# TensorE schedule of the chunk loop: position of the bond-score matmuls and pacing of the segment-sum matmuls against the next chunk's gathers

A Trainium2 kernel in raw Bass, reviewed for correctness before it was run.

## The reference

~~~python
import numpy as np
import jax
import jax.numpy as jnp
def _softmax(x, axis=-1):
    return jax.nn.softmax(x, axis=axis)
def _gelu(x):
    return jax.nn.gelu(x, approximate=True)
def _silu(x):
    return jax.nn.silu(x)
def _sigmoid(x):
    return jax.nn.sigmoid(x)
def _layernorm(x, axis=-1, eps=1e-05):
    m = jnp.mean(x, axis=axis, keepdims=True)
    v = jnp.var(x, axis=axis, keepdims=True)
    return (x - m) / jnp.sqrt(v + eps)
def _scatter_add(tgt, idx, src, axis=0):
    return tgt.at[idx].add(src)
def _segment_sum(src, seg, n):
    return jax.ops.segment_sum(src, seg, n)
kernel_name = 'mk_gnn_preln_d1_gnn_r8_646952'
def setup_inputs(seed: int=0):
    np.random.seed(seed)
    _w = jnp.asarray
    def _rec_inputs():
        import jax
        import jax.numpy as jnp
        _gk = jax.random.key(seed)
        x = -0.000202 + 1 * jax.random.normal(jax.random.fold_in(_gk, 1), (12500, 64), jnp.float32)
        src = jax.random.randint(jax.random.fold_in(_gk, 2), (200000,), 0, 12500, jnp.int32)
        dst = jax.random.randint(jax.random.fold_in(_gk, 3), (200000,), 0, 12500, jnp.int32)
        _o = jnp.argsort(dst, stable=True)
        src = src[_o]
        dst = dst[_o]
        edge_attr_64 = -8.16379e-05 + 0.999858 * jax.random.normal(jax.random.fold_in(_gk, 12), (200000, 64), jnp.float32)
        return (x, src, dst, edge_attr_64)
    x, src, dst, edge_attr_64 = _rec_inputs()
    def _L0_gnn_setup():
        import jax, jax.numpy as jnp
        import numpy as np
        N_NODES = 12500
        N_EDGES = 200000
        IN_SIZE = 64
        OUT_SIZE = 64
        N_HEADS = 2
        NEG_SLOPE = 0.2
        BN_EPS = 1e-05
        key = jax.random.key(seed)
        ks = jax.random.split(key, 8)
        atom = jax.random.normal(ks[0], (N_NODES, IN_SIZE), dtype=jnp.float32)
        bond = jax.random.normal(ks[1], (N_EDGES, IN_SIZE), dtype=jnp.float32)
        W = jax.random.normal(ks[2], (IN_SIZE, OUT_SIZE * N_HEADS), dtype=jnp.float32) * 0.1
        attn_l = jax.random.normal(ks[3], (N_HEADS, OUT_SIZE), dtype=jnp.float32) * 0.1
        attn_r = jax.random.normal(ks[4], (N_HEADS, OUT_SIZE), dtype=jnp.float32) * 0.1
        bn_gamma = jnp.ones((OUT_SIZE,), dtype=jnp.float32)
        bn_beta = jnp.zeros((OUT_SIZE,), dtype=jnp.float32)
        src = jax.random.randint(ks[5], (N_EDGES,), 0, N_NODES, dtype=jnp.int32)
        dst = jax.random.randint(ks[6], (N_EDGES,), 0, N_NODES, dtype=jnp.int32)
        return {'atom': atom, 'bond': bond, 'W': W, 'attn_l': attn_l, 'attn_r': attn_r, 'bn_gamma': bn_gamma, 'bn_beta': bn_beta, 'src': src, 'dst': dst}
    _L0_gnn_all = _L0_gnn_setup()
    _L0_gnn_in = {k: v for k, v in _L0_gnn_all.items() if k in ('W', 'attn_l', 'attn_r', 'bn_gamma', 'bn_beta')}
    del _L0_gnn_all
    return {'x': x, 'src': src, 'dst': dst, 'edge_attr_64': edge_attr_64, 'L0_gnn_W': _L0_gnn_in['W'], 'L0_gnn_attn_l': _L0_gnn_in['attn_l'], 'L0_gnn_attn_r': _L0_gnn_in['attn_r'], 'L0_gnn_bn_gamma': _L0_gnn_in['bn_gamma'], 'L0_gnn_bn_beta': _L0_gnn_in['bn_beta']}
def reference(x, src, dst, edge_attr_64, L0_gnn_W, L0_gnn_attn_l, L0_gnn_attn_r, L0_gnn_bn_gamma, L0_gnn_bn_beta):
    import jax
    import jax.numpy as jnp
    def _L0_gnn_ref(atom, bond, W, attn_l, attn_r, bn_gamma, bn_beta, src, dst):
        import jax, jax.numpy as jnp
        import numpy as np
        N_NODES = 12500
        N_EDGES = 200000
        IN_SIZE = 64
        OUT_SIZE = 64
        N_HEADS = 2
        NEG_SLOPE = 0.2
        BN_EPS = 1e-05
        N = atom.shape[0]
        H, D = attn_l.shape
        h_edge = ((atom[src] + bond) @ W).reshape(-1, H, D)
        h_node = (atom @ W).reshape(-1, H, D)
        el = jnp.einsum('ehd,hd->eh', h_edge, attn_l)
        er = jnp.einsum('nhd,hd->nh', h_node, attn_r)
        s = el + er[dst]
        s = jnp.where(s > 0, s, NEG_SLOPE * s)
        smax = jax.ops.segment_max(s, dst, num_segments=N)
        ex = jnp.exp(s - smax[dst])
        denom = jax.ops.segment_sum(ex, dst, num_segments=N)
        alpha = ex / denom[dst]
        ft = jax.ops.segment_sum(h_edge * alpha[..., None], dst, num_segments=N)
        h = ft.mean(axis=1)
        mu = h.mean(axis=0)
        var = h.var(axis=0)
        h = (h - mu) / jnp.sqrt(var + BN_EPS) * bn_gamma + bn_beta
        h = jax.nn.relu(h)
        return h
    h = jnp.maximum(_layernorm(x, axis=-1), 0.0)
    x = x + _L0_gnn_ref(h, edge_attr_64, L0_gnn_W, L0_gnn_attn_l, L0_gnn_attn_r, L0_gnn_bn_gamma, L0_gnn_bn_beta, src, dst)
    return x
_drawn_inputs = setup_inputs
def setup_inputs(seed=0):
    import zlib
    import numpy as np
    out = dict(_drawn_inputs(seed))
    spreads = {'L0_gnn_bn_gamma': (1.0, 0.2), 'L0_gnn_bn_beta': (0.0, 0.1)}
    factors = {}
    for name, (base, spread) in spreads.items():
        noise = np.random.default_rng([zlib.crc32(name.encode()), seed]).standard_normal(out[name].shape)
        drawn = base * np.exp(spread * noise) if base else spread * noise
        out[name] = jnp.asarray(drawn.astype(out[name].dtype))
    for name, factor in factors.items():
        out[name] = (out[name] * factor).astype(out[name].dtype)
    return out
~~~

## The kernel before

This version passed the check below.

Parts that the change does not touch are left out, as marked.

~~~python
import concourse.bass as bass
from concourse import mybir
from contextlib import ExitStack
N, E, F, H = 12500, 200000, 64, 2
P = 128
EPP = 2
GROUP = P * EPP
WIN = 32
CG = 16
CT = CG * EPP
NQ = 4
GQ, TQ = CG // NQ, CT // NQ
RAW = 2
LEAD = 5
CHUNK = CG * GROUP
OC = P // CG
NCH = -(-E // CHUNK)
NGR = -(-E // GROUP)
NGP = NCH * CG
RP = 112
RG = NGP // RP
assert RP * RG == NGP
FULL = E // GROUP
TAIL = E - FULL * GROUP
assert FULL + 1 == NGR
FH = F + H
NB4 = 4
NOG = -(-NCH // OC)
OWC = H * OC * NB4
EPAD = NGP * GROUP
NACC = N + WIN
NP_, NB = 125, 100
assert NP_ * NB == N
PS = (0, 112, 125)
EW_ROWS = 12512
F1 = F + 1
BIG = 1.0e37
NEG_SLOPE, LN_EPS, BN_EPS = 0.2, 1e-5, 1e-5
BP = 96
GT = 125
SROW = H + H * (F + 1)
assert E % GT == 0 and N % GT == 0
NR = 2
ZBL = NP_ * NR
NZ = N // ZBL
assert NZ * ZBL == N
LAG = 2
BN6 = 6
PRE = NZ - 6
NH = N // EPP
ROW_BUFS = 4
ROW_FIRST = NCH - 1
BATCH = 16
BATCHES = (3, 2)
ROW_SPAN, ROW_SHARE = 8, 5
COL_G = 12
COL_FIRST = NCH
COL_BUFS = 4
COL_BATCH = 32
COL_BATCHES = (6, 1)
COL_ROUND = sum(COL_BATCHES)
def col_tiles(c):
    if c < COL_FIRST:
        return []
    return [(j, COL_G) for j in range(1 if c % 4 == 1 or c == NCH - 1 else EPP)]
def cols_upto(c):
    return sum(len(col_tiles(i)) for i in range(c + 1))
def col_batches_upto(c):
    n = cols_upto(c) * P // COL_BATCH
    return n - n // COL_ROUND, n // COL_ROUND
def row_tiles(c):
    if c < ROW_FIRST:
        return []
    if c == NCH - 1:
        return [(0, NGR - 1 - c * CG)]
    m = c - ROW_FIRST
    return [(EPP - 1, CG - 1)] if (m + 1) * ROW_SHARE // ROW_SPAN > m * ROW_SHARE // ROW_SPAN else []
ROW_CHUNKS = [c for c in range(NCH) if row_tiles(c)]
def rows_of_tile(c, j, g):
    return min(P, E - (c * CG + g) * GROUP - j * P)
def rows_due(n):
    return sum(rows_of_tile(c, *row_tiles(c)[0]) for c in ROW_CHUNKS[n % ROW_BUFS:n + 1:ROW_BUFS])
ZIN = NZ - 1
def z_upto(c):
    return max(0, min(c - LAG + 1 + 2 * (c == NCH - 1), ZIN))
def gnn_kernel(nc, x, src, dst, ea, w_l, gb_l, src_l, src_q, src_c, dst_l, dst_pad, dst_n, dst_r, base_l, base_q, base_o, ea_t, out):
    f32, i32, u8 = mybir.dt.float32, mybir.dt.int32, mybir.dt.uint8
    ALU, ACT, AX = mybir.AluOpType, mybir.ActivationFunctionType, mybir.AxisListType
    def view(ap, dims, off=0):
        return bass.AP(ap.tensor, ap.offset + off, [list(ap.ap[0])] + [list(d) for d in dims])
    with ExitStack() as ctx:
        def sb(name, shape, dt=f32):
            return ctx.enter_context(nc.sbuf_tensor(name, shape, dt))
        def sem(name):
            return ctx.enter_context(nc.semaphore(name))
        h_tab = nc.dram_tensor("h_tab", (N, FH), f32, kind="Internal").ap()
        er_tab = nc.dram_tensor("er_tab", ((EW_ROWS + WIN) * H,), f32, kind="Internal").ap()
        hT_tab = nc.dram_tensor("hT_tab", (F, N), f32, kind="Internal").ap()
        state_tab = nc.dram_tensor("state_tab", (N, SROW), f32, kind="Internal").ap()
        acc = sb("acc", [P, H, NACC])
        accf = acc[:, :, :].rearrange("p h n -> p (h n)")
        GS, ES, BS = CT * FH, CT * F1, CG // 2 * GROUP
        XR = GS + ES + BS
        work = sb("work", [P, XR + NZ * NR * F])
        assert XR <= NZ * NR * F and (NCH - 1) % 2 == 0 and EPP * NH == N
        gat = [view(work[:, :], [[CG * FH, EPP], [FH, CG], [1, FH]], i * XR) for i in range(2)]
        edge = [view(work[:, :], [[CG * F1, EPP], [F1, CG], [1, F1]], i * XR + GS) for i in range(2)]
        bt = [view(work[:, :], [[GROUP, CG // 2], [1, GROUP]], i * XR + GS + ES) for i in range(2)]
        xres = view(work[:, :], [[NR * F, NZ], [1, NR * F]], XR)
        zT = view(accf, [[NP_, NZ], [1, NP_]])
        Z_IN = NZ - 5
        HALF = F // H
        CP = P - HALF
        hT_cols = view(acc[CP:P, 0, :], [[NACC, H], [1, N]])
        onehot = sb("onehot", [P, CT, WIN])
        scaled = sb("scaled", [P, CT, H, WIN])
        ohT_i = sb("ohT_i", [P, NB4, GROUP], i32)
        ohT = ohT_i[:, :, :].bitcast(f32)
        srcI = sb("srcI", [P, NCH, EPP, CG], i32)
        rel_i = sb("rel_i", [P, NCH, EPP, CG], i32)
        rel = rel_i[:, :, :, :].bitcast(f32)
        er_run = sb("er_run", [P, NOG, WIN, H])
        er_idx = sb("er_idx", [P, NOG], i32)
        er_all = sb("er_all", [P, NOG * OWC])
        er_st = sb("er_st", [P, NB4, H, CG])
        own = sb("own", [P, NB4, CG])
        elh = sb("elh", [P, 2, EPP, H, CG])
        offs = sb("offs", [P, P], i32)
        coffs, coffs_t, coffs_u = (sb(n, [P, EPP * P], i32) for n in ("coffs", "coffs_t", "coffs_u"))
        row_tile = sb("row_tile", [P, ROW_BUFS, FH])
        cols = sb("cols", [P, COL_BUFS, H, P])
        col_w = sb("col_w", [P, H, H, CG])
        raw_mv = sb("raw_mv", [P, 2, EPP, CG])
        ident = sb("ident", [P, P])
        ones = sb("ones", [P, P])
        iota_i = sb("iota_i", [P, WIN], i32)
        part_i = sb("part_i", [P, 1], i32)
        part = sb("part", [P, 1])
        zero1 = sb("zero1", [P, 1])
        wlr = sb("wlr", [P, 2 * H])
        wlr2 = sb("wlr2", [P, EPP * 2 * H])
        wpair = sb("wpair", [P, CG // 2, H, CG])
        wb = sb("wb", [P, H, F])
        flag = sb("flag", [P, 1], i32)[BP:BP + 1]
        flag_n = sb("flag_n", [P, 2])[BP:BP + 1]
        wz = sb("wz", [F1, H, F1])
        gb = sb("gb", [P, 2])
        R2 = H * CG
        s_low = sb("s_low", [R2, GROUP])
        sdif = sb("sdif", [R2, GROUP])
        pT = sb("pT", [R2, GROUP])
        drow_i = sb("drow_i", [R2, GROUP + 2], i32)
        pen = sb("pen", [R2, GROUP + 1])
        pen_first = sb("pen_first", [R2, GROUP])
        pen_last = sb("pen_last", [R2, GROUP])
        lanes = sb("lanes", [P, max(3 * GROUP, NGP)])
        scans = lanes[0:R2, 0:2 * GROUP]
        fw, bw = scans[:, 0:GROUP], scans[:, GROUP:2 * GROUP]
        mx = lanes[0:R2, 2 * GROUP:3 * GROUP]
        bases = lanes[BP:BP + 1, 0:NGP].bitcast(i32)
        TAILC, HEADC, CONNF, LINKF, CONNB, LINKB = range(6)
        ends = sb("ends", [R2, 6, R2])
        rows = sb("rows", [R2, 6, R2])
        tail_in = sb("tail_in", [1, H, CG + 1])
        head_in = sb("head_in", [1, H, CG + 1])
        carry = sb("carry", [R2, 2, R2])
        cin, cout = (carry[0:1, i, :].rearrange("p (h g) -> p h g", h=H) for i in range(2))
        cc = sb("cc", [R2, 2, R2])
        fmax = sb("fmax", [1, H, 1])
        fdif = sb("fdif", [1, H])
        fexp = sb("fexp", [1, H])
        rden = sb("rden", [P, NR, H])
        zw = sb("zw", [P, NR, H, F])
        zn = sb("zn", [P, 2, NR, F])
        stats = sb("stats", [P, NZ * BN6 + 3])
        raw_stats = sb("raw_stats", [P, 2])
        pre = stats[:, PRE * BN6:PRE * BN6 + 3]
        fold = sb("fold", [P, 2, P])
        eps1 = sb("eps1", [P, 1])
        col = sb("col", [P, 9])
        BOTH, MU, AVG, DEV, VAR, STD, SCALE, SHIFT = (slice(a, b) for a, b in ((0, 2), (2, 3), (3, 4), (4, 5), (5, 6), (6, 7),
# ... lines 182 to 184 left out
        GW = GROUP + 1
# ... lines 186 to 214 left out
        CLEAR = [(taken[0], H * NACC), (0, NB * F), (NB * F, 2 * NB * F), (2 * NB * F, taken[0])]
# ... lines 216 to 233 left out
        pt = [ctx.enter_context(nc.psum_tensor(f"pt{i}", [P, 512], f32)) for i in range(2)]
        p_s = ctx.enter_context(nc.psum_tensor("p_s", [P, 512], f32))
        p_m = ctx.enter_context(nc.psum_tensor("p_m", [P, 512], f32))
        p_r = ctx.enter_context(nc.psum_tensor("p_r", [P, 512], f32))
        p_q = ctx.enter_context(nc.psum_tensor("p_q", [P, 512], f32))
        po = [ctx.enter_context(nc.psum_tensor(f"po{i}", [P, 512], f32)) for i in range(2)]
# ... lines 240 to 252 left out
        QS = [(0, 24), (24, 48), (48, 72), (72, 100)]
        TURN = [(0, 2)] + [(b, b + 4) for b in range(2, NZ, 4)]
        assert TURN[-1][1] == NZ
        AFF = [(0, 2), (2, 6), (6, 10), (10, 18), (18, 26), (26, 38), (38, NZ)]
        OUT = [(0, 2), (2, 6), (6, 14), (14, 22), (22, 30), (30, 38), (38, 46), (46, NZ)]
# ... lines 258 to 267 left out
        drow_in = sem("drow_in")
        gat_in = [[sem(f"gat_in{q}_{k}") for k in range(NQ)] for q in range(2)]
        htab_in = sem("htab_in")
        ertab_in = sem("ertab_in")
# ... lines 272 to 383 left out
        SUMS = 2 * (NCH - 1) + len(sums_of(NCH - 1))
        def tiles_of(c, k):
            return [(j, g) for g in range(k * GQ, (k + 1) * GQ) for j in range(EPP)
                    if (c * CG + g) * GROUP + j * P < E
                    and (j, g) not in row_tiles(c) + col_tiles(c)]
        def far_regs(c, o0, o1):
            return nc.values_load_multi_w_load_instructions(
                offs[c:c + 1, o0:o1], engines=[mybir.EngineType.SP], min_val=0, max_val=(N - 1) * FH * 4,
                skip_runtime_bounds_check_because="src and dst hold numbers of nodes")[1]
        col_batches = [(c, j, r0) for c in range(NCH) for j, g in col_tiles(c) for r0 in range(0, P, COL_BATCH)]
        assert len(col_batches) <= COL_ROUND * (NCH - COL_FIRST)
        def col_regs(c, o0, o1, which):
            return nc.values_load_multi_w_load_instructions(
                coffs[c:c + 1, o0:o1], engines=[which], min_val=0, max_val=N - 1,
                skip_runtime_bounds_check_because="src and dst hold numbers of nodes")[1]
        h_bytes = h_tab.rearrange("n f -> (n f)").bitcast(u8)
        def gathers_upto(c, k):
            return sum(len(tiles_of(i, k)) for i in range(c % 2, c + 1, 2))
        def if_flag(eng, which):
# ... lines 403 to 412 left out
        HT = [(i, min(i + 4, NB // EPP)) for i in range(0, NB // EPP, 4)]
        HT_OF = [[n for n, (i, _) in enumerate(HT) if b0 <= i * EPP < b1] for b0, b1 in QS]
# ... lines 415 to 421 left out
        ENG = mybir.EngineType
# ... lines 423 to 425 left out
        def _(sp):
            sp.dma_start(srcI[:, 0:RAW], src_l[:, 0:RAW]).then_inc(src0_in, 16)
            sp.dma_start(srcI[:, RAW:NCH], src_l[:, RAW:NCH]).then_inc(src_in, 16)
            sp.dma_start(drw_i[0:RP], bass.AP(dst_pad.tensor, 1, [[GROUP, RP], [RP * GROUP, RG], [1, GW]])).then_inc(drw_in, 16)
            def load_bond(c):
# ... lines 431 to 467 left out
            assert len(batches) <= sum(BATCHES) * (NCH - ROW_FIRST + 1)
            def load_rows(c, part):
                b0 = sum(BATCHES) * (c - ROW_FIRST + 1) + part * BATCHES[0]
                for n, r0 in batches[b0:b0 + BATCHES[part]]:
                    if n >= ROW_BUFS:
                        sp.wait_ge(e_ok, NQ * (ROW_CHUNKS[n - ROW_BUFS] + 1))
# ... lines 474 to 524 left out
        def _(pool):
# ... lines 526 to 536 left out
            def keep_step(c, at):
                if c >= LEAD:
                    keep_step_late(c, at)
                elif c == RAW + 2:
                    if at == 7:
                        pool.wait_ge(sums_made, 2 * (c - 2))
                    elif at == 16:
                        pool.wait_ge(p_turned, c - 1)
                    elif at == 27:
                        pool.wait_ge(p_turned, c)
                elif c == RAW + 1:
                    if at == 4:
                        pool.wait_ge(scores_made, c - 2)
# ... lines 550 to 553 left out
                    elif at == 27:
                        pool.wait_ge(p_turned, c - 1)
                elif c == RAW:
                    if at == 15:
                        pool.wait_ge(own_turned, 1)
                    elif at == 22:
                        pool.wait_ge(er_added, 1)
                    elif at == 28:
                        pool.wait_ge(e_ok, NQ * RAW)
                elif c == RAW - 1 and 3 <= at <= 24 and at % 3 == 0:
                    pool.wait_ge(hT_ok, len(HT) - (25 - at) // 2)
            def keep_step_late(c, at):
# ... lines 566 to 568 left out
                elif at == (13 if last else 17):
                    pool.wait_ge(p_turned, c - (c == LEAD or last))
                elif last and at == 22:
                    pool.wait_ge(sums_made, 2 * c)
            def gather(c, k):
                q = c % 2
                if c >= 2:
                    pool.wait_ge(e_ok, NQ * (c - 2) + k + 1)
                for n, (j, g) in enumerate(tiles_of(c, k), EPP * GQ * k):
                    keep_step(c, n)
                    row = gat[q][:, j, g, 0:F] if c < RAW else gat[q][:, j, g, :]
                    pool.indirect_dma_start(out=row, out_offset=None, in_=x if c < RAW else h_tab,
                                            in_offset=bass.IndirectOffsetOnAxis(ap=srcI[:, c, j, g:g + 1], axis=0)
                                            ).then_inc(gat_in[q][k], 16)
            pool.wait_ge(src0_in, 16)
            for k in range(NQ):
# ... lines 585 to 596 left out
            pool.wait_ge(htab_in, 32)
            for c in range(RAW, NCH):
                for k in range(NQ):
                    gather(c, k)
# ... lines 601 to 756 left out
                act.wait_ge(y_ok, 1 + [t1 for _, t1 in TURN].index(b1))
                act.dma_start(y_rows[PS[1]:NP_, b0:b1], xres[PS[1]:NP_, b0:b1]).then_inc(out_in, 16)
        @block.tensor
        def _(pe):
            mm = nc.tensor.matmul
            def z_block(b, made, kept):
                before = [a for a in range(b) if z_bank(a) is z_bank(b)]
                if before:
                    pe.wait_ge(kept, before[-1] + 1)
                for r in range(NR):
                    for hd in range(H):
                        c0 = (r * H + hd) * F1
                        m = mm(z_bank(b)[0:NP_, c0:c0 + F1], view(acc[0:F1, hd, 0:1], [[NR, NP_]], b * ZBL + r),
                               wz[:, hd, :], start=True, stop=True)
                m.then_inc(made, 1)
            def z_turn(b, read, turned):
                pe.wait_ge(read, b + 1)
                nc.tensor.transpose(z_turned(b), zn[0:NP_, b % 2].rearrange("p r f -> p (r f)"), ident[0:NP_, 0:NP_]
                                    ).then_inc(turned, 1)
            def er_table():
                for n, (i0, i1) in enumerate(HT):
                    pe.wait_ge(h_ok, 1 + [n in ns for ns in HT_OF].index(True))
                    if n >= 2:
                        pe.wait_ge(hT_ok, n - 1)
                    for i in range(i0, i1):
                        m = nc.tensor.transpose(ht_bank(n)[:, i - i0, :],
                                                xln[0:NP_, EPP * i:EPP * (i + 1), :].rearrange("p b f -> p (b f)"),
                                                ident[0:NP_, 0:NP_])
                    m.then_inc(hT_made, 1)
                    if n:
                        er_of(n - 1)
                er_of(len(HT) - 1)
            def er_of(n):
                pe.wait_ge(hT_ok, n + 1)
                for i in range(*HT[n]):
                    m = mm(p_s[0:NP_, i * EPP * 2 * H:(i + 1) * EPP * 2 * H], hT(n)[:, i - HT[n][0], :], wlr2[:, :],
                           start=True, stop=True)
                m.then_inc(er_rounds, 1)
            pe.wait_ge(ident_ok, 1)
            pe.wait_ge(wr_ok, 1)
            for i in range(H):
                m = mm(wb_ps[:, i * F:(i + 1) * F], wB[:, i, :], ident[0:F, 0:F], start=True, stop=True)
            m.then_inc(wl_turned, 1)
            er_table()
            def turn(c, k):
                n = NQ * c + k
                if k == 0:
                    pe.wait_ge(bt_in[c % 2], 16 * (c // 2 + 1))
                if n >= 2:
                    pe.wait_ge(e_ok, n - 1)
                if k == NQ - 1 and col_tiles(c):
                    pe.wait_ge(cols_ok, col_batches_upto(c)[0])
                    pe.wait_ge(cols_dve_ok, col_batches_upto(c)[1])
                for j in range(EPP):
                    for i in range(2):
                        at = (j * 2 + i) * P
                        m = nc.tensor.transpose(pt[n % 2][:, at:at + P], bt[c % 2][:, 2 * k + i, j * P:(j + 1) * P], ident[:, :])
                        if (j, GQ * k + 2 * i) in col_tiles(c):
                            for h in range(H):
                                m = mm(pt[n % 2][:, at + h * HALF:at + (h + 1) * HALF],
                                       cols[0:HALF, (cols_upto(c - 1) + j) % COL_BUFS, h, :], ident[0:HALF, 0:HALF],
                                       start=False, stop=True, skip_group_check=True)
                m.then_inc(bond_turned, 1)
            def bond_scores(c):
                if c:
                    pe.wait_ge(scores_ok, c)
                for i in range(CG // 2):
                    m = mm(sT_ps, wpair[:, i, :, :].rearrange("p h g -> p (h g)"), bt[c % 2][:, i, :],
                           start=(i == 0), stop=False, skip_group_check=True)
                m.then_inc(bond_scored, 1)
            def col_scores(c):
                for j, g in col_tiles(c):
                    for i in range(H):
                        m = mm(sT_ps[:, j * P:(j + 1) * P], col_w[0:HALF, i, :, :].rearrange("p h g -> p (h g)"),
                               cols[0:HALF, (cols_upto(c - 1) + j) % COL_BUFS, i, :], start=False, stop=False,
                               skip_group_check=True)
                    m.then_inc(cols_read, 1)
            def own_turn():
                pe.wait_ge(own_in, 16 * NOG)
                for q in range(NOG):
                    n, cs = min(P, NGP - q * P), min(OC, NCH - q * OC)
                    for a in range(CG // NB4):
                        for hd in range(H):
                            c0 = q * OWC + hd * OC * NB4
                            m = mm(po[0][a * WIN:(a + 1) * WIN, c0:c0 + cs * NB4], er_run[0:n, q, :, hd],
                                   view(ident[0:n, :], [[CG, cs], [1, NB4]], a * NB4), start=True, stop=True)
                m.then_inc(own_turned, 1)
            def near_scores(c):
                pe.wait_ge(near_ok, c + 1)
                for b in range(NB4):
                    m = mm(sT_ps, er_st[:, b, :, :].rearrange("p h g -> p (h g)"), ohT[:, b, :], start=False, stop=False,
                           skip_group_check=True)
                m.then_inc(er_added, 1)
            def far_scores(c):
                pe.wait_ge(elh_ok, NQ * (c + 1))
                for j in range(EPP):
                    m = mm(sT_ps[:, j * P:(j + 1) * P], elh[:, c % 2, j, :, :].rearrange("p h g -> p (h g)"), ident[:, :],
                           start=False, stop=True, skip_group_check=True)
                m.then_inc(scores_made, 1)
            pe.wait_ge(hT_ok, len(HT))
            turn(0, 0)
            turn(0, 1)
            pe.wait_ge(er_ok, 1)
            bond_scores(0)
            turn(0, 2)
            turn(0, 3)
            pe.wait_ge(odd_ok, 1)
            mm(odd_ps, ones[0:RP, :], odd_n[0:RP, 0:1], start=True, stop=True).then_inc(odd_sum, 1)
            turn(1, 0)
            turn(1, 1)
            own_turn()
            near_scores(0)
            turn(1, 2)
            turn(1, 3)
            def chunk(c):
                new_z = range(z_upto(c - 1), z_upto(c)) if c >= LAG else range(0)
                if c == NCH - 1:
                    pe.wait_ge(sums_added, 2 * c)
                    z_block(NZ - 4, z_made, zT_ok)
                    z_turn(NZ - 5, z_ok, zT_made)
                far_scores(c)
                for b in z_seen(c) if c < NCH - 1 else [NZ - 4]:
                    z_turn(b, z_ok, zT_made)
                if c == NCH - 1:
                    pe.wait_ge(e_ok, NQ * c + NQ - 1)
                    z_block(NZ - 3, z_made, zT_ok)
                    z_block(NZ - 2, z_made, zT_ok)
                if RAW <= c + 1 < NCH:
                    turn(c + 1, 0)
                    turn(c + 1, 1)
                pe.wait_ge(open_exp, c + 1)
                mm(fb_ps, ones[0:1, 0:F1], fexp[:, :], start=True, stop=True).then_inc(open_all, 1)
                pe.wait_ge(p_ok, c + 1)
                for j in range(EPP):
                    m = nc.tensor.transpose(p_e[:, :, j, :], pT[:, j * P:(j + 1) * P], ident[0:R2, 0:R2])
                m.then_inc(p_turned, 1)
                if RAW <= c + 1 < NCH:
                    turn(c + 1, 2)
                if c == NCH - 2:
                    for b in new_z:
                        pe.wait_ge(sums_added, 2 * c)
                        z_block(b, z_made, zT_ok)
                if c == NCH - 1:
                    z_turn(NZ - 3, z_ok, zT_made)
                    pe.wait_ge(zT_ok, NZ - 3)
                pe.wait_ge(e_ok, NQ * (c + 1))
                for i, (g0, g1) in enumerate(sums_of(c)):
                    if g0 == 0 or c == NCH - 1:
                        pe.wait_ge(scaled_ok, c + 1 + i)
                    if c and g0 % 8 == 0:
                        pe.wait_ge(sums_added, 2 * (c - 1) + g0 // 8 + 1)
                    for g in range(g0, g1):
                        bank, w0 = sum_home(c, g)
                        for j in range(EPP):
                            m = mm(bank[0:F1, w0:w0 + H * WIN], edge[c % 2][:, j, g, :],
                                   scaled[:, j * CG + g, :, :].rearrange("p h w -> p (h w)"),
                                   start=(j == 0), stop=(j == EPP - 1))
                    m.then_inc(sums_made, 1)
                if c + 1 < NCH:
                    bond_scores(c + 1)
                    near_scores(c + 1)
                if RAW <= c + 1 < NCH:
                    turn(c + 1, 3)
                    col_scores(c + 1)
                if c < NCH - 2:
                    for b in new_z:
                        pe.wait_ge(sums_added, 2 * c)
                        z_block(b, z_made, zT_ok)
            def closing():
                chunk(NCH - 2)
                chunk(NCH - 1)
                pe.wait_ge(sums_added, SUMS)
                z_block(NZ - 1, z_made, zT_ok)
                z_turn(NZ - 2, z_ok, zT_made)
                z_turn(NZ - 1, z_ok, zT_made)
            for c in range(NCH - 2):
                chunk(c)
            with if_flag(pe, ENG.PE):
                closing()
                with pe.Fori(0, E // GT) as i:
                    pe.wait_ge(q_diag, i + 1)
                    mm(p_s[0:GT, 0:H * GT], ones[0:GT, 0:GT], g_diag.rearrange("p h e -> p (h e)"),
                       start=True, stop=True).then_inc(q_scores, 1)
                    pe.wait_ge(q_terms, i + 1)
                    mm(p_m[0:GT, 0:H * F1], g_same, g_u.rearrange("p h f -> p (h f)"),
                       start=True, stop=True).then_inc(q_sum, 1)
                pe.sem_inc(q_state_turned, 1)
                with pe.Fori(0, N // GT) as b:
                    pe.wait_ge(q_state_in, b * 16 + 16)
                    pe.wait_ge(q_state_ok, b + 1)
                    for hd in range(H):
                        m = mm(p_r[0:F1, hd * GT:(hd + 1) * GT], g_old[:, H + hd * F1:H + (hd + 1) * F1],
                               ident[0:GT, 0:GT], start=True, stop=True)
                    m.then_inc(q_state_turned, 1)
                pe.wait_ge(q_done, 1)
                for b in range(NZ):
                    z_block(b, r_made, r_kept)
                    z_turn(b, r_ok, r_turned)
            with pe.Else():
                closing()
            pe.wait_ge(bn_step, 1)
            mm(p_s[:, 0:2], fold[:, 0, :], col[:, BOTH], start=True, stop=True)
            mm(p_s[:, 2:3], fold[:, 1, :], col[:, 0:1], start=True, stop=True).then_inc(bn_sum, 1)
            for n, (b0, b1) in enumerate(TURN):
                pe.wait_ge(z_normed, 1 + [b0 < a1 for _, a1 in AFF].index(True))
                if n >= len(out_banks):
                    pe.wait_ge(y_ok, n - len(out_banks) + 1)
                for b in range(b0, b1):
                    m = nc.tensor.transpose(out_banks[n % len(out_banks)][0:NP_, (b - b0) * NR * F:(b - b0 + 1) * NR * F],
                                            view(accf, [[NZ, NP_]], b), ident[:, :])
                m.then_inc(z_back, 1)
        @block.vector
        def _(dve):
            v = nc.vector
            done = [v_steps, 0]
            def step(ins):
                done[1] += 1
                ins.then_inc(done[0], 1)
                dve.wait_ge(done[0], done[1])
            def also(ins):
                done[1] += 1
                ins.then_inc(done[0], 1)
            def signal(s):
                dve.sem_inc(s, 1)
            step(v.memset(ones[:, :], 1.0))
            step(v.memset(zero1[:, :], 0.0))
            step(v.memset(zrow[:, :], 0.0))
            step(v.memset(wlr2[:, :], 0.0))
            step(v.memset(wpair[:, :, :, :], 0.0))
            step(v.memset(own[:, :, :], 0.0))
            step(v.memset(row_tile[:, :, :], 0.0))
            step(v.memset(col_w[:, :, :, :], 0.0))
            step(v.memset(ends[:, :, :], 0.0))
            step(v.memset(carry[:, :, :], 0.0))
            for r in range(CG // NB4):
                step(v.memset(view(own[r * WIN:(r + 1) * WIN, 0, :], [[CG + 1, NB4]], r * NB4), 1.0))
            step(v.memset(wz[:, :, :], 0.0))
            step(v.memset(eps1[:, :], BN_EPS))
            step(v.memset(pre[:, 0:1], float(PRE * NP_)))
            step(v.memset(tail_in[:, :, 0:1], -BIG))
            step(v.memset(head_in[:, :, CG:CG + 1], -BIG))
            for q in range(2):
                step(v.memset(edge[q][:, :, :, F:F1], 1.0))
            def rows_of(c, k):
                q, g0, g1 = c % 2, GQ * k, GQ * (k + 1)
                if k < NQ - 1 or not row_tiles(c):
                    return [(gat[q][:, :, g0:g1, :], slice(0, EPP), g0, g1)]
                n = ROW_CHUNKS.index(c) % ROW_BUFS
                if c == NCH - 1:
                    g = row_tiles(c)[0][1]
                    return [(gat[q][:, :, g0:g, :], slice(0, EPP), g0, g),
                            (row_tile[:, n:n + 1, :].unsqueeze(2), slice(0, 1), g, g + 1)]
                return [(gat[q][:, 0:1, g0:g1, :], slice(0, 1), g0, g1),
                        (gat[q][:, 1:2, g0:g1 - 1, :], slice(1, 2), g0, g1 - 1),
                        (row_tile[:, n:n + 1, :].unsqueeze(2), slice(1, 2), g1 - 1, g1)]
            def make_e(c, k):
                q = c % 2
                dve.wait_ge(gat_in[q][k], 16 * gathers_upto(c, k))
                if k == NQ - 1 and row_tiles(c):
                    n = ROW_CHUNKS.index(c)
                    dve.wait_ge(rows_in[n % ROW_BUFS], 16 * rows_due(n))
                for rows_h, js, g0, g1 in rows_of(c, k):
                    copied = v.tensor_copy(elh[:, q, js, :, g0:g1], rows_h[:, :, :, F:FH].rearrange("p j g h -> p j h g"))
                copied.then_inc(elh_ok, 1)
                dve.wait_ge(bond_turned, NQ * c + k + 1)
                turned = pt[k % 2][:, :].rearrange("p (j g f) -> p j g f", j=EPP, g=GQ)
                for rows_h, js, g0, g1 in rows_of(c, k):
                    added = v.tensor_tensor(edge[q][:, js, g0:g1, 0:F], rows_h[:, :, :, 0:F],
                                            turned[:, js, g0 - GQ * k:g1 - GQ * k, :], ALU.add)
                added.then_inc(e_ok, 1)
                fresh = [jg for jg in col_tiles(c + 2) if jg not in col_tiles(c)] if k == NQ - 1 and c + 2 < NCH else []
                if fresh:
                    dve.wait_ge(e_ok, NQ * (c + 1))
                    dve.wait_ge(elh_ok, NQ * (c + 1))
                    for j, g in fresh:
                        step(v.memset(gat[q][:, j, g, :], 0.0))
            per_row = [[CG, EPP], [1, CG], [0, F]]
            def centred(c):
                h = gat[c][:, :, :, 0:F]
                for k in range(NQ):
                    dve.wait_ge(gat_in[c][k], 16 * gathers_upto(c, k))
                step(v.tensor_reduce(g_mean, h, AX.X, ALU.add))
                step(v.tensor_scalar(far_m, g_mean, 1.0 / F, None, ALU.mult))
                step(v.tensor_tensor(h, h, view(far_m, per_row), ALU.subtract))
                signal(raw_centred)
            def normalised(c):
                h = gat[c][:, :, :, 0:F]
                dve.wait_ge(raw_squared, c + 1)
                step(v.tensor_reduce(g_var, prod, AX.X, ALU.add))
                step(v.tensor_scalar(g_var, g_var, 1.0 / F, LN_EPS, ALU.mult, ALU.add))
# ... lines 1047 to 1107 left out
            step(v.tensor_copy(iota, iota_i[:, :]))
            step(v.tensor_copy(part[:, :], part_i[:, :]))
            dve.wait_ge(base_in, 16 * (1 + CG // NB4))
            for a in range(CG // NB4):
                w = slice(a * WIN, (a + 1) * WIN)
                step(v.tensor_scalar(tgt[w], base_4[w].rearrange("p c b -> p (c b)"), part[w], float(-a * WIN),
                                     ALU.add, ALU.add))
            dve.wait_ge(drw_in, 16)
# ... lines 1116 to 1240 left out
            def chunk(c):
# ... lines 1242 to 1247 left out
                else:
                    if c >= RAW:
                        make_e(c, NQ - 1)
                    for b in z_seen(c):
# ... lines 1252 to 1286 left out
                else:
                    also(v.tensor_copy(tail_in[:, :, 0:1], tail_in[:, :, CG:CG + 1]))
                    base += base_regs(c, 4, 8)
                if RAW <= c + 1 < NCH:
                    make_e(c + 1, 0)
                if last:
# ... lines 1293 to 1315 left out
                for b in z_seen(c) if not last else []:
                    z_stat_halves(b)
                if RAW <= c + 1 < NCH - 1:
                    make_e(c + 1, 1)
                if c + 1 < NCH:
# ... lines 1321 to 1328 left out
                for i, (g0, g1) in enumerate(sums_of(c)):
                    dve.wait_ge(sums_made, 2 * c + i + 1)
                    for g in range(g0, g1):
                        at = acc[0:F1, :, bass.ds(base[g], WIN)]
                        bank, w0 = sum_home(c, g)
                        added = v.tensor_tensor(at, at, bank[0:F1, w0:w0 + H * WIN].rearrange("p (h w) -> p h w", h=H),
                                                ALU.add)
                        if i and g == g0:
                            added.wait_op(sums_added, 2 * c + i, "sem-ge")
                        else:
# ... lines 1339 to 1341 left out
                        else:
                            added.then_inc(sums_added, 1)
                    if i < COL_BATCHES[1] and COL_FIRST - 2 <= c < NCH - 2:
                        load_cols(c, i)
                    if g1 == 8 and RAW <= c + 1 < NCH:
                        make_e(c + 1, 2 if c + 1 < NCH - 1 else 1)
            def closing():
# ... lines 1349 to 1449 left out
_INS = ["x", "src", "dst", "edge_attr_64"]
def kernel(**inputs):
# ... lines 1452 to 1486 left out
    for name, given in [(n, inputs[n]) for n in _INS] + list(lay.items()):
        a = _np.ascontiguousarray(given)
        arrays[f"in_{name}"] = a
        args.append(nc.dram_tensor(f"in_{name}", a.shape, _mybir.dt.from_np(a.dtype), kind="ExternalInput").ap())
    args.append(nc.dram_tensor("out_0", (N, F), _mybir.dt.float32, kind="ExternalOutput").ap())
# ... lines 1492 to 1495 left out
~~~

## The change

The change fills idle TensorE time in each chunk. The bond part of the next chunk's scores is issued as soon as the first two bond turns are done, instead of after the segment sums. The segment-sum matmuls of the steady-state chunks are then spread out by letting each block of four groups wait until a given number of the next chunk's 32 gathers has landed, as listed in `PACE`. The arithmetic is meant to stay the same.

~~~diff
--- before.py
+++ after.py
@@ -44,8 +44,9 @@
 ZBL = NP_ * NR
 NZ = N // ZBL
 assert NZ * ZBL == N
 LAG = 2
+PACE = (12, 16, 20, 24)
 BN6 = 6
 PRE = NZ - 6
 NH = N // EPP
 ROW_BUFS = 4
@@ -883,8 +884,9 @@
                     z_block(NZ - 2, z_made, zT_ok)
                 if RAW <= c + 1 < NCH:
                     turn(c + 1, 0)
                     turn(c + 1, 1)
+                    bond_scores(c + 1)
                 pe.wait_ge(open_exp, c + 1)
                 mm(fb_ps, ones[0:1, 0:F1], fexp[:, :], start=True, stop=True).then_inc(open_all, 1)
                 pe.wait_ge(p_ok, c + 1)
                 for j in range(EPP):
@@ -905,16 +907,20 @@
                         pe.wait_ge(scaled_ok, c + 1 + i)
                     if c and g0 % 8 == 0:
                         pe.wait_ge(sums_added, 2 * (c - 1) + g0 // 8 + 1)
                     for g in range(g0, g1):
+                        if g % GQ == 0 and LEAD <= c < NCH - 2:
+                            k, part = divmod(PACE[g // GQ], EPP * GQ)
+                            pe.wait_ge(gat_in[(c + 1) % 2][k], 16 * (gathers_upto(c - 1, k) + part))
                         bank, w0 = sum_home(c, g)
                         for j in range(EPP):
                             m = mm(bank[0:F1, w0:w0 + H * WIN], edge[c % 2][:, j, g, :],
                                    scaled[:, j * CG + g, :, :].rearrange("p h w -> p (h w)"),
                                    start=(j == 0), stop=(j == EPP - 1))
                     m.then_inc(sums_made, 1)
                 if c + 1 < NCH:
-                    bond_scores(c + 1)
+                    if c + 1 < RAW:
+                        bond_scores(c + 1)
                     near_scores(c + 1)
                 if RAW <= c + 1 < NCH:
                     turn(c + 1, 3)
                     col_scores(c + 1)
~~~

## The check

The check is the build for the chip, then a run in the instruction-level simulator with its race detector on. The run must end, and the outputs must be finite and agree with the reference within bounds. The ways it can end:

A. it passes
B. a data race: two accesses to the same memory (SBUF, PSUM or DRAM) that nothing orders, a PSUM bank conflict among them
C. a semaphore race: a wait that different increments can meet, or an increment or clear that is not ordered with a wait and can change what the wait sees
D. deadlock or hang: instructions wait on each other for ever, whether the build finds the cycle, the simulator stops, or the run times out
E. NaN or inf turns up in an output or on the way
F. wrong values: finite, but they differ from the reference by more than the check allows
G. a read of memory that was never written or still holds another tile's data, or an access out of bounds
H. the build refuses the kernel: no space, an operand or instruction that the hardware rules do not allow, or a check of the builder such as low-precision accumulation
I. the chip stops the program with an error

## The review, before the run

**Early `bond_scores(c + 1)`: buffers.** It reads `bt[(c + 1) % 2]`. `turn(c + 1, 0)` runs just before it and waits `bt_in[c % 2]` for that chunk, so the data has landed. `turn(c + 1, 3)` still comes later, so a reload of `bt` must still wait for the last turn. Chunk 1 keeps the old place through `if c + 1 < RAW`. Each chunk is therefore scored exactly once, and `bond_scored` keeps its count.

**Early `bond_scores(c + 1)`: PSUM.** It overwrites `sT_ps` after `pe.wait_ge(scores_ok, c)`, called with c + 1, so chunk c's scores must have been read. It opens the group with `start=(i == 0)`. The group now stays open across the `fb_ps` matmul, the `p_e` transposes, `turn(c + 1, 2)`, the sums and, at c = 47, a `z_block`.

If any of these shared the bank and quadrant, its start flag would clear the written bits, and `near_scores` would overwrite instead of add. The bank assignments are not shown. However, `er_of` fills `p_s`, and `er_ok` is awaited right before `bond_scores(0)`, which points to `sT_ps` in `p_s`. The turns use `pt`. The sums appear to use `po`. `odd_ps` already ran inside chunk 0's open group. Sharing with `fb_ps` or `p_e` is possible but unlikely.

**Early `bond_scores(c + 1)`: deadlock.** It waits for chunk c's scores to be read, after `far_scores(c)` was issued. `open_exp` and `p_ok` are computed from those scores. No cycle is visible, provided `scores_ok` does not depend on `open_all` or `p_turned`.

**Pacing: counts.** `EPP * GQ` is 8, so `PACE` gives (k, part) = (1, 4), (2, 0), (2, 4), (3, 0). The guard selects c = 5..46. `gathers_upto(c - 1, k)` has the parity of c + 1, so the base is right. `row_tiles` is empty before chunk 48 and `col_tiles` is always empty, so each quarter has 8 gathers and every wait can be reached. The two waits with part 0 ask for counts already reached through chunk c − 1.

**Pacing: deadlock.** The gathers of chunk c + 1 need `e_ok` of chunk c − 1. At step 17 they need `p_turned >= c + 1`, which TensorE raises before the sums of chunk c. The step-22 wait on `sums_made` applies to the last chunk only, and `c < NCH - 2` excludes that. An earlier pool step is left out, but it should name an earlier event.

**Pacing: what the semaphore proves.** This is the least trusted place: `pe.wait_ge(gat_in[(c + 1) % 2][k], 16 * (gathers_upto(c - 1, k) + part))` with part = 4. Each quarter issues eight indirect DMAs, all with `.then_inc(gat_in[q][k], 16)`, and nothing makes one wait for another.

For c = 5, k = 1, chunks 0, 2 and 4 give a base of 24. The wait is for 16 · 28 = 448, while eight increments can carry the semaphore from 384 to 512. Any four of the eight can meet it, or partial counts from more of them. The Trainium skill's "DMA: Bandwidth & Descriptors" says DMAs on one queue have no guaranteed completion order, and warns about in-flight DMAs sharing a semaphore.

TensorE reads no gathered bytes on the strength of this wait, so values would not suffer. As a semaphore relation it is still ambiguous. Every earlier visible `gat_in` wait asks for the full total of the quarter, and the next increments on that semaphore are held back by `e_ok`. Other visible DMA waits also use complete totals or separate semaphores (`src0_in` and `src_in`, `16 * NOG`). A detector that checks which increments can satisfy a wait should stop at chunk 5's first paced wait.

Chunk c + 3's increments are not the problem. Those gathers follow chunk c + 2's step 17, hence `p_turned` of chunk c + 1, hence the paced wait.

**Numerics, shapes, uninitialised reads.** Operands, dtypes and accumulation order within `sT_ps` are unchanged.

Chances: A 34%, B 6%, C 46%, D 6%, E 1%, F 5%, G 1%, H 1%, I 0%.

Forecast: C.

## The result

The version failed with a semaphore race.

~~~text
SemaphoreRace: PE (I-7212) waits for semaphore $116 gat_in0_1 >= 448, which can be met by Pool (I-1419) (incremented it to 400), Pool (I-1422) (incremented it to 416), Pool (I-1425) (incremented it to 432), Pool (I-1428) (incremented it to 448) and also by Pool (I-1431) (incremented it to 464), Pool (I-1434) (incremented it to 480), Pool (I-1437) (incremented it to 496), Pool (I-1440) (incremented it to 512): on hardware the wait may pass after either.
~~~

## The repair

A later version passed the same check. Against the failing version:

~~~diff
--- before.py
+++ after.py
@@ -39,19 +39,18 @@
 BP = 96
 GT = 125
 SROW = H + H * (F + 1)
 assert E % GT == 0 and N % GT == 0
 NR = 2
 ZBL = NP_ * NR
 NZ = N // ZBL
 assert NZ * ZBL == N
 LAG = 2
-PACE = (12, 16, 20, 24)
 BN6 = 6
 PRE = NZ - 6
 NH = N // EPP
 ROW_BUFS = 4
 ROW_FIRST = NCH - 1
 BATCH = 16
 BATCHES = (3, 2)
 ROW_SPAN, ROW_SHARE = 8, 5
 COL_G = 12
@@ -902,21 +901,18 @@
                     z_turn(NZ - 3, z_ok, zT_made)
                     pe.wait_ge(zT_ok, NZ - 3)
                 pe.wait_ge(e_ok, NQ * (c + 1))
                 for i, (g0, g1) in enumerate(sums_of(c)):
                     if g0 == 0 or c == NCH - 1:
                         pe.wait_ge(scaled_ok, c + 1 + i)
                     if c and g0 % 8 == 0:
                         pe.wait_ge(sums_added, 2 * (c - 1) + g0 // 8 + 1)
                     for g in range(g0, g1):
-                        if g % GQ == 0 and LEAD <= c < NCH - 2:
-                            k, part = divmod(PACE[g // GQ], EPP * GQ)
-                            pe.wait_ge(gat_in[(c + 1) % 2][k], 16 * (gathers_upto(c - 1, k) + part))
                         bank, w0 = sum_home(c, g)
                         for j in range(EPP):
                             m = mm(bank[0:F1, w0:w0 + H * WIN], edge[c % 2][:, j, g, :],
                                    scaled[:, j * CG + g, :, :].rearrange("p h w -> p (h w)"),
                                    start=(j == 0), stop=(j == EPP - 1))
                     m.then_inc(sums_made, 1)
                 if c + 1 < NCH:
                     if c + 1 < RAW:
                         bond_scores(c + 1)
~~~

## Which parts matter

Each of these was run through the same check:

- only the part of the repair at lines 911 to 913 (from `if g % GQ == 0 and LEAD <= c < NCH - 2:`) of the failing version: passed the check

## Why

**The lines.** The fault is the wait added inside the segment-sum loop:

`if g % GQ == 0 and LEAD <= c < NCH - 2:`
`k, part = divmod(PACE[g // GQ], EPP * GQ)`
`pe.wait_ge(gat_in[(c + 1) % 2][k], 16 * (gathers_upto(c - 1, k) + part))`

**The arithmetic.** `GQ` is 16 // 4 = 4 and `EPP` is 2, so one quarter of a chunk has eight gathers. `LEAD` is 5, so the first trip that meets the guard is c = 5. There, at g = 0, `PACE[0]` is 12 and `divmod(12, 8)` gives k = 1, part = 4. The semaphore is `gat_in[0][1]`, named `gat_in0_1`.

`gathers_upto(4, 1)` counts chunks 0, 2 and 4, eight each, so 24. The threshold is 16 · (24 + 4) = 448. This is the wait in the message.

**The race.** Chunk 6's quarter 1 issues eight indirect DMAs, each with `.then_inc(gat_in[q][k], 16)`. They start only after `pool.wait_ge(e_ok, NQ * (c - 2) + k + 1)`. VectorE raises that count after its own wait for the full 384. The eight then carry the semaphore from 384 through 400, 416 and so on to 512, exactly the eight increments listed.

In the simulated order the first four reach 448. No wait shown orders the completions of the eight against each other, and the message lists the last four as able to meet 448 as well. The wait means "some four of eight", or a mixture of partial counts. It does not mean the first four, and the checker refuses that.

The wait at g = 8 has the same shape: `PACE[2]` is 20, so k = 2, part = 4. It stands later in the same trip and the message does not reach it. `PACE[1]` and `PACE[3]` give part 0. Those waits ask for totals that chunk c − 1 had already reached, so they hold nothing back.

**Why the older waits are clean.** `dve.wait_ge(gat_in[q][k], 16 * gathers_upto(c, k))` asks for the full total of a quarter. All of that quarter's increments are needed, and the next ones on that semaphore come only after `e_ok` shows that VectorE passed this wait. No other set of increments can meet it.

**The repair.** Deleting the three lines removes the ambiguous wait. The run of that part alone passed the check, so it is sufficient. The removal of `PACE` only drops a constant that is no longer used.

It is a cure, not merely a silenced check. The segment-sum matmuls read `edge` and `scaled`, which are ordered by `pe.wait_ge(e_ok, NQ * (c + 1))` and `pe.wait_ge(scaled_ok, c + 1 + i)`. No operand depended on the deleted wait. The pacing is given up with it.

The other half of the change, the early `bond_scores(c + 1)`, is still present in the passing version. It has nothing to do with the failure.

**Not settled.** Whether pacing on complete quarters (the threshold 16 · (`gathers_upto(c - 1, k)` + 8)) would pass was not run; its ordering against the omitted steps of the gather loop is open. The outputs of the failing version were not shown, and neither is any timing.

## On a chip

On a chip the wait could pass before the first four gathers have fully landed, because each DMA's count comes from engines that finish independently and a later DMA's early completions on a shared semaphore can fill the count, as the Trainium skill's "DMA: Bandwidth & Descriptors" states. In the code shown no read relies on this wait, so the harm would be a varying start time of the segment sums rather than wrong values. This rests on that page and on the `e_ok` and `scaled_ok` waits; no chip run is shown.

## The review in hindsight

The review forecast C and named the right line and the right trip. The step that decided it was to turn the pacing constant into a semaphore value and compare it with the increments in flight: "The wait is for 16 · 28 = 448, while eight increments can carry the semaphore from 384 to 512. Any four of the eight can meet it". The message shows the same threshold, 448, and the same end value, 512.

A second useful step kept apart two questions: whether wrong data can be read, and whether the wait has one meaning. The review saw that "TensorE reads no gathered bytes on the strength of this wait" and still did not treat that as closing the matter. It also compared the new wait with the older ones, which ask for complete totals.

Its doubts about `sT_ps` sharing a bank with `fb_ps` or `p_e` were fair given the omitted assignments. The partial run settles them for this check, since the early `bond_scores(c + 1)` passed. No real flaw shows.

## What to carry to other kernels

When a change adds a wait on a DMA semaphore, write out the threshold and list every increment that may be in flight when the wait is reached. If the threshold lies inside a batch of DMAs that share the semaphore, it does not say which of them have landed, and here the race detector refused it although no read in the code shown depended on it. A wait for the full total of a batch, with the next batch held back until that total has been seen, has one meaning. A wait added only for pacing needs the same check as one that guards data.
